# A change to a kernel

A Trainium2 kernel in raw Bass. Each change is traced through the code before it is run; then its result is given, and at the end why.

## The inputs

From the reference program:

~~~python
kernel_name = 'mk_xattn_ffn_d1_seqx_r8_09ea27'
~~~

The reference program's inputs, by name, type and shape:

~~~text
x: float32 [16, 64, 256]
ctx_2048: float32 [16, 64, 256]
L0_xattn_w: float32 [256]
L0_xattn_u: float32 [256]
L0_ffn_gate_w: float32 [256, 32]
L0_ffn_w_gate: float32 [32, 256, 96]
L0_ffn_w_up: float32 [32, 256, 96]
L0_ffn_w_down: float32 [32, 96, 256]
~~~

## The kernel

This version passes the check below. Parts that the changes do not touch are left out, as marked.

~~~python
from contextlib import ExitStack
import concourse.bass as bass
from concourse import mybir
F32 = mybir.dt.float32
F32R = mybir.dt.float32r
BF16 = mybir.dt.bfloat16
ALU = mybir.AluOpType
ACT = mybir.ActivationFunctionType
AX = mybir.AxisListType
P = 128
TOP = 8
EPS = 1e-5
LIMIT = 60.0
class Chain:
    def __init__(self, engine, sem):
        self.engine, self.sem, self.count, self.turn = engine, sem, 0, None
    def add(self, instruction):
        self.count += 1
        instruction.then_inc(self.sem, 1)
        return self.count if self.turn is None else self.turn * self.per_turn + self.count
    def wait(self, value):
        self.engine.wait_ge(self.sem, value)
    def link(self, instruction):
        self.wait(self.add(instruction))
# ... lines 25 to 30 left out
class Unit:
    def __init__(self, n, tile, tiles, slot, norms, capped, by_log=False):
        self.n, self.tile, self.tiles, self.slot = n, tile, tiles, slot
        self.first_norm, self.second_norm = norms or (None, None)
        self.capped = capped
# ... lines 36 to 38 left out
def program(nc, x, ctx_in, decay, bonus, gate_w, w_gate, w_up, w_down, out):
    NB, S, C = x.shape
    E, _, INTER = w_gate.shape
    T = NB * S
    TILES = T // P
    HALF = T // 2
    HT = TILES // 2
    KT = C // P
    BPT = P // S
    NT = 2
    CAP = 2 * (T * TOP // E)
    FT = E * INTER // P
    EG = 4
    GT = EG * INTER // P
    GF = EG * INTER
    QI = P // EG
    GROUPS = E // EG
    assert GT * P == GF and GT * QI == INTER and CAP >= HALF and KT == 2 and GROUPS % 2 == 0
    PART = KT * GF
    assert PART == GT * C
    xt = x.rearrange("b s c -> (b s) c").rearrange("(n p) c -> p n c", p=P)
    ct = ctx_in.rearrange("b s c -> (b s) c").rearrange("(n p) c -> p n c", p=P)
# ... lines 61 to 63 left out
    wd_dram = w_down.rearrange("e (j q) c -> e q j c", q=QI)
    with ExitStack() as stack:
        def sb(name, shape, dt=F32):
            return stack.enter_context(nc.sbuf_tensor(name, shape, dt))
        def sem(name):
            return stack.enter_context(nc.semaphore(name))
        ident = sb("ident", [P, P])
        ident_bf = sb("ident_bf", [P, P], BF16)
# ... lines 72 to 79 stand in the diff
        bonus_sb = sb("bonus_sb", [P, KT])
        near = sb("near", [P, KT])
        shrink = sb("shrink", [P, KT])
        shift = sb("shift", [P, KT])
        gain = sb("gain", [P, KT])
        factors = [sb(f"factors{i}", [P, n * BPT * KT, S]) for i, n in enumerate((NT, 1))]
        gate_sb = sb("gate_sb", [P, KT, E])
        gate_hi = sb("gate_hi", [P, KT, E], F32R)
        gate_lo = sb("gate_lo", [P, KT, E], F32R)
        x_sb = sb("x_sb", [P, TILES, C])
        ctx_sb = sb("ctx_sb", [P, HT, C])
        ctx_tile = sb("ctx_tile", [P, 1, C])
# ... lines 92 to 98 stand in the diff
        def norm_sets(name, shape):
            return [sb(f"{name}{i}", shape(n)) for i, n in enumerate((NT, NT, 1, 1))]
        PAIRS = BPT * KT
        stats, mv = norm_sets("stats", lambda n: [P, n, 6]), norm_sets("mv", lambda n: [P, n, 2])
        var, rstd = norm_sets("var", lambda n: [P, n]), norm_sets("rstd", lambda n: [P, n])
        neg_mean, offset = norm_sets("neg_mean", lambda n: [P, n]), norm_sets("offset", lambda n: [P, n])
        normed = norm_sets("normed", lambda n: [P, n, C])
        keys = sets("keys", lambda n: [P, n * PAIRS, S])
        state = sets("state", lambda n: [P, 2, n * PAIRS, S])
# ... lines 108 to 151 stand in the diff
        ctx_landed, tile_landed = [sem(f"ctx_landed{i}") for i in range(2)], sem("tile_landed")
        small_landed, gate_landed = sem("small_landed"), sem("gate_landed")
# ... lines 154 to 160 stand in the diff
        var_ready, rstd_ready = sem("var_ready"), sem("rstd_ready")
        k_normed, k_turned, v_turned = sem("k_normed"), sem("k_turned"), sem("v_turned")
        weights_ready, keys_ready, den_ready, inv_ready = sem("weights_ready"), sem("keys_ready"), sem("den_ready"), sem("inv_ready")
# ... lines 164 to 173 stand in the diff
        LATER = HT
        def later(n):
            return Unit(n, n + 2, 1, 2, (n * 2, n * 2 + 1), True)
        early = Unit(2, HT, 1, 2, (2, 5), True, by_log=True)
        first_routed = [Unit(n, NT * n, NT, n, None, False) for n in range(2)]
        early_routed = Unit(2, HT, 1, 2, None, True)
        def later_routed(n):
            return Unit(n, n + 2, 1, 2, None, True)
        ROUTED = 2 + LATER
        TURNS = GROUPS // 2
        STEPS = GROUPS * GT
        TURN_STEPS = 2 * GT
        def raw_parts(slot, part):
            r = raw[slot][:, part, :]
            if part < 2:
                return r.rearrange("p (n j q) -> p j n q", j=GT, q=QI)
            return r
        def split_view(w, slot, part):
            v = w[slot][:, part, :]
            if part < 2:
                return v.rearrange("p (j n q) -> p j n q", j=GT, q=QI)
            return v
        def up_weight(w, slot, part, k, j):
            at = (j * KT + k) * P
            return w[slot][:, part, at:at + P]
        def down_weight(w, slot, j):
            return w[slot][:, 2, j * C:(j + 1) * C]
        block = stack.enter_context(nc.Block())
        @block.sync
        def _(sp):
            sp.dma_start(x_sb[:, 0:1, :], xt[:, 0:1, :]).then_inc(x_landed[0], 16)
# ... lines 205 to 237 stand in the diff
                sp.dma_start(ot[:, tiles, :], x1[:, tiles, :]).then_inc(out_stored, 16)
            sp.wait_ge(out_stored, 64)
        @block.gpsimd
        def _(pool):
            pool.sem_inc(t_lo_ready, 1)
# ... lines 243 to 249 stand in the diff
            pool.affine_select(out=ident[:], in_=ident[:], compare_op=ALU.not_equal, fill=1.0, base=0,
                               pattern=[[-1, P]], channel_multiplier=1).then_inc(consts_ready, 1)
            pool.affine_select(out=ident_bf[:], in_=ident_bf[:], compare_op=ALU.not_equal, fill=1.0, base=0,
# ... lines 253 to 261 stand in the diff
                if not isinstance(group, int) or group >= 2:
                    pool.wait_ge(down_done, (group - 1) * GT + 2)
                pool.tensor_tensor(split_view(wlo, slot, part), raw_parts(slot, part),
                                   split_view(whi, slot, part).bitcast(F32), ALU.subtract).then_inc(w_lo_ready, 1)
            pool.wait_ge(consts_ready, 2)
            def power(u, norm):
                pool.wait_ge(var_ready, norm + 1)
                row = u.norm_slot(norm)
                chain.link(pool.tensor_tensor(rstd[row][:], var[row][:], neg_half[:, 0:u.tiles], ALU.pow))
                pool.tensor_tensor(offset[row][:], neg_mean[row][:], rstd[row][:], ALU.mult).then_inc(rstd_ready, 1)
            def keep_low(u):
                pool.wait_ge(h_lo_ready, u.n + 1)
                pool.tensor_copy(h_lo[:, :, bass.ds(u.tile * P, P)], tile_lo[:].bitcast(F32)).then_inc(h_lo_kept, 1)
            for u in (*first_units, early):
                power(u, u.first_norm)
            for part in range(3):
                split_low(0, part, 0)
            for u in first_units:
                power(u, u.second_norm)
            def product_low(n, k):
                pool.wait_ge(t_hi_ready, n + 2)
                pool.wait_ge(down_done, n + 1)
                pool.tensor_tensor(t_lo[k % 2][:], t_sb[:], t_hi[k % 2][:].bitcast(F32), ALU.subtract).then_inc(t_lo_ready, 1)
            def turn(half, it, front, back, final=False):
                for k in range(TURN_STEPS):
                    if not final or k < TURN_STEPS - 1:
                        product_low(it * TURN_STEPS + (half * STEPS + k), k)
# ... lines 289 to 292 left out
                    ahead = k // GT + 1
                    if ahead == 1 or not final:
                        split_low(ahead % 2, k % GT, it * 2 + (half * GROUPS + ahead))
# ... lines 296 to 298 left out
            with pool.Fori(0, TURNS - 2) as again:
                chain.enter(again, 2)
                turn(0, again + 1, later(again + 4), later(again + 3))
            chain.leave(TURNS - 2)
            turn(0, TURNS - 1, None, later(TURNS + 1))
            with pool.Fori(0, TURNS - 1) as it:
                turn(1, it, None, None)
            turn(1, TURNS - 1, None, None, final=True)
        @block.scalar
        def _(act):
            act.dma_start(x_sb[:, 1:NT, :], xt[:, 1:NT, :]).then_inc(x_landed[0], 16)
            act.dma_start(decay_sb[:], decay.rearrange("(p k) -> p k", k=KT)).then_inc(small_landed, 16)
            act.dma_start(bonus_sb[:], bonus.rearrange("(p k) -> p k", k=KT)).then_inc(small_landed, 16)
            act.dma_start(ctx_sb[:, 0:NT, :], ct[:, 0:NT, :]).then_inc(ctx_landed[0], 16)
# ... lines 313 to 315 left out
            chain = Chain(act, act_chain)
            def decay_factors(n, table):
                act.wait_ge(small_landed, 32)
                act.wait_ge(zeroed, 1)
                for k in range(KT):
                    rows = table[:, k * n * BPT:(k + 1) * n * BPT, 1:]
                    nc.scalar.activation(rows, rows, ACT.Exp, bias=decay_sb[:, k:k + 1]).then_inc(factors_ready, 1)
# ... lines 323 to 325 left out
            def exps(u):
                act.wait_ge(k_turned if u.slot < 2 else v_turned, u.n + 1)
                per = u.tiles * BPT
                for to in (keys[u.slot], den_ps[u.slot]):
                    for k in range(KT):
                        rows = slice(k * per, (k + 1) * per)
                        last = nc.scalar.activation(to[:, rows, :], den_ps[u.slot][:, rows, :], ACT.Exp, bias=shift[:, k:k + 1])
                    if to is keys[u.slot]:
                        last.then_inc(weights_ready, 1)
                last.then_inc(keys_ready, 1)
            def norm_apply(u, src, ready, norm):
                act.wait_ge(rstd_ready, norm + 1)
                row = u.norm_slot(norm)
                for t in range(u.tiles):
                    tile = u.tile + t
                    last = nc.scalar.activation(normed[row][:, t, :], src[:, bass.ds(tile, 1), :] if u.slot == 2 else src[:, tile, :],
                                                ACT.Identity, bias=offset[row][:, t:t + 1], scale=rstd[row][:, t:t + 1])
                last.then_inc(ready, 1)
            def norm_x(u):
                act.wait_ge(x_landed[u.slot], 32 if u.slot == 0 else 16)
                norm_apply(u, x_sb, k_normed, u.first_norm)
            def norm_h(u):
                norm_apply(u, x1, h_normed, u.second_norm)
            def invert(u):
# ... lines 350 to 358 stand in the diff
                fr = h_ps[u.slot][:, 0:KT * cols].rearrange("p (k t) -> p k t", k=KT)
                if u.slot < 2:
                    at = u.tile * P
                    nc.scalar.activation(h_hi[:, :, at:at + cols], fr, ACT.Copy).then_inc(h_hi_ready, 1)
                else:
                    nc.scalar.activation(tile_hi[:], fr, ACT.Copy).then_inc(h_hi_ready, 1)
                    act.wait_ge(h_hi_ready, u.n + 1)
                    nc.scalar.activation(h_hi[:, :, bass.ds(u.tile * P, P)], tile_hi[:].bitcast(F32), ACT.Copy)
            def route_exps(u):
                act.wait_ge(max_ready, u.n + 1)
                for t in range(u.tiles):
                    at = wts[u.slot][:, t, :]
# ... lines 371 to 379 stand in the diff
                nc.scalar.activation(table_out[:], table_in[:], ACT.Silu).then_inc(silu_fetched, 1)
            def split_high(slot, part, group):
                act.wait_ge(raw_landed[slot], group * 40 + (80 - slot * 40))
                if not isinstance(group, int) or group >= 2:
                    act.wait_ge(down_done, (group - 1) * GT + 2)
                nc.scalar.activation(split_view(whi, slot, part), raw_parts(slot, part), ACT.Copy).then_inc(w_hi_ready, 1)
            nc.scalar.preload_act_table_set("natural_log_exp_and_others")
            norm_x(first_units[0])
            decay_factors(NT, factors[0])
# ... lines 389 to 393 left out
            decay_factors(1, factors[1])
            act.wait_ge(gate_landed, 16)
            nc.scalar.activation(gate_hi[:], gate_sb[:], ACT.Copy).then_inc(gate_hi_ready, 1)
            invert(first_units[0])
            exps(early)
            for part in range(2):
# ... lines 400 to 406 stand in the diff
                take_h(u)
            invert(early)
            for u in first_routed:
                route_exps(u)
# ... lines 411 to 417 stand in the diff
                act.wait_ge(down_done, n + 1)
                nc.scalar.activation(t_hi[k % 2][:], t_sb[:], ACT.Copy).then_inc(t_hi_ready, 1)
            def turn(half, it, front, back, routed, before=None, first_turn=False, final=False):
                def first_step():
                    if first_turn:
                        for u in first_routed:
                            take_route(u)
                    elif before:
# ... lines 426 to 430 left out
                def all_exps():
                    if front:
                        exps(front)
                    route_exps(routed)
                    fetch_silu(it * 2)
                beside = {0: first_step, 1: norms, 2: lambda: take_h(back), 3: all_exps}
                if not front:
                    beside[5] = lambda: take_route(routed)
                if half == 0 and not first_turn:
                    fetch_silu(it * 2 - 1)
                for k in range(TURN_STEPS):
                    step(it * TURN_STEPS + (half * STEPS + k), k, beside.get(k) if half == 0 else None)
                    ahead = k // GT + 1
                    if ahead == 1 or not final:
                        split_high(ahead % 2, k % GT, it * 2 + (half * GROUPS + ahead))
            turn(0, 0, later(3), early, early_routed, first_turn=True)
            with act.Fori(1, TURNS - 1) as it:
                turn(0, it, later(it + 3), later(it + 2), later_routed(it + 2), later_routed(it + 1))
            turn(0, TURNS - 1, None, later(TURNS + 1), later_routed(TURNS + 1), later_routed(TURNS))
            with act.Fori(0, TURNS - 1) as it:
                turn(1, it, None, None, None)
            turn(1, TURNS - 1, None, None, None, final=True)
        @block.tensor
        def _(pe):
            def turn_kv(u):
                if u is first_units[0]:
                    pe.wait_ge(consts_ready, 1)
# ... lines 458 to 460 left out
                else:
                    pe.wait_ge(tile_landed, (u.n - 1) * 16)
                    if u is not early:
                        pe.wait_ge(h_normed, u.n)
                    context = ctx_tile[:]
                for to, src, turned in ((k_ps[u.slot], normed[u.slot][:], k_turned), (v_ps[u.slot], context, v_turned)):
                    if turned is v_turned and u.slot < 2:
                        pe.wait_ge(ctx_landed[u.slot], 16)
                    for t in range(u.tiles):
                        rows = src[:, t, :].rearrange("p (c k) -> p k c", k=KT)
                        for k in range(KT):
                            at = (k * u.tiles + t) * P
                            last = nc.tensor.transpose(to[:, at:at + P], rows[:, k, :], ident[:])
                    last.then_inc(turned, 1)
            def turn_mixed(u):
                pe.wait_ge(mixed_ready, u.n + 1)
                for t in range(u.tiles):
                    for k in range(KT):
                        at = (t * KT + k) * P
                        last = nc.tensor.transpose(mixed_ps[u.slot][:, at:at + P],
                                                   mixed[u.slot][:, (k * u.tiles + t) * P:(k * u.tiles + t + 1) * P], ident[:])
                last.then_inc(mixed_turned, 1)
            def turn_h(u):
                pe.wait_ge(h_normed, u.n + 1)
                if u.slot == 2:
                    pe.wait_ge(route_ready, u.n)
                    if u is early:
                        pe.wait_ge(counted, 1)
                for t in range(u.tiles):
                    rows = normed[u.norm_slot(u.second_norm)][:, t, :].rearrange("p (c k) -> p k c", k=KT)
                    for k in range(KT):
                        at = (k * u.tiles + t) * P
                        last = nc.tensor.transpose(h_ps[u.slot][:, at:at + P], rows[:, k, :], ident[:])
                last.then_inc(h_turned, 1)
            def logits(u):
                if u is first_routed[0]:
# ... lines 497 to 499 left out
                for t in range(u.tiles):
                    if u.slot < 2:
                        cols = slice((u.tile + t) * P, (u.tile + t + 1) * P)
                        hi, lo = h_hi[:, :, cols], h_lo[:, :, cols]
# ... lines 504 to 506 left out
                    for n, (a, b, k) in enumerate(terms):
                        last = nc.tensor.matmul(logits_ps[u.slot][:, t * E:(t + 1) * E], a[:, k, :], b[:, k, :],
                                                start=(n == 0), stop=(n == len(terms) - 1))
                last.then_inc(logits_ready, 1)
            def first_counts():
                pe.wait_ge(mask_ready, 2)
                pe.wait_ge(consts_ready, 2)
                chosen = [mask[slot][:, t, :] for slot in range(2) for t in range(NT)]
                for n, m in enumerate(chosen):
                    last = nc.tensor.matmul(first_counts_ps, ones_bf[:], m, start=(n == 0), stop=(n == len(chosen) - 1))
                last.then_inc(ranks_ready, 1)
            def ranks(u):
# ... lines 519 to 537 stand in the diff
                terms = [(w, h, k) for k in range(KT) for w, h in ((whi, h_hi), (whi, h_lo), (wlo, h_hi))]
                for i, (w, h, k) in enumerate(terms):
# ... lines 540 to 549 stand in the diff
                    pe.wait_ge(w_lo_ready, group * 3 + 3)
                pe.wait_ge(t_hi_ready, n + 2)
                def product(t, a, b, stop=False):
                    return nc.tensor.matmul(y_tile(t), a[odd][:, t * P:(t + 1) * P], down_weight(b, slot, j), start=False, stop=stop)
                for t in range(HT):
                    product(t, t_hi, whi)
                    product(t, t_hi, wlo)
                pe.wait_ge(t_lo_ready, n + 2)
                for t in range(HT):
                    last = product(t, t_lo, whi, last_step and t % NT == NT - 1)
                    if last_step and t == NT - 1:
                        last.then_inc(y_ready, 1)
                last.then_inc(down_done, 1)
            def keep_clock(count):
                for i in range(count):
                    nc.tensor.matmul(bank[7][:], zeros_bf[:, 0:P], zeros_bf[:], start=(i == 0), stop=(i == count - 1))
            def start_sums():
                for m in range(KT):
                    nc.tensor.matmul(y_ps[m][:], zeros_bf[:, 0:P], zeros_bf[:], start=True, stop=False)
            def turn(half, it, front, back, routed, first_turn=False, last_turn=False):
                for k in range(TURN_STEPS):
# ... lines 571 to 587 stand in the diff
                        project(n + 1, 1, 0, 0, 0, GROUPS)
                    if back and k == 1:
                        turn_h(back)
                    if front and k == 1:
                        turn_kv(front)
                    if back and k == 2:
                        logits(routed)
                    if front and k == 5:
                        turn_mixed(front)
                    if k > 0:
                        down(n - 1, (k - 1) // GT, (k - 1) % GT, (k - 1) % 2, it * 2 + (half * GROUPS + (k - 1) // GT))
                    elif not first_turn:
                        down(n - 1, 1, GT - 1, 1, None)
# ... lines 601 to 611 stand in the diff
            for u in (*first_units, early):
                turn_kv(u)
            pe.wait_ge(inv_ready, 1)
            keep_clock(7)
            turn_mixed(first_units[0])
            turn_mixed(first_units[1])
            keep_clock(12)
            turn_h(first_units[0])
            turn_h(first_units[1])
            logits(first_routed[0])
            logits(first_routed[1])
            project(0, 0, 0, 0, 0, 0)
# ... lines 624 to 630 stand in the diff
            with pe.Fori(1, TURNS - 1) as it:
                turn(0, it, later(it + 3), later(it + 2), later_routed(it + 2))
            turn(0, TURNS - 1, None, later(TURNS + 1), later_routed(TURNS + 1), last_turn=True)
            down(STEPS - 1, 1, GT - 1, 1, None, last_step=True)
            turn(1, 0, None, None, None, first_turn=True)
            with pe.Fori(1, TURNS - 1) as it:
                turn(1, it, None, None, None)
            turn(1, TURNS - 1, None, None, None, last_turn=True)
            down(2 * STEPS - 1, 1, GT - 1, 1, None, last_step=True)
        @block.vector
        def _(dve):
            dve.sem_inc(t1_ready, 1)
            dve.sem_inc(t_ready, 1)
            chain = Chain(dve, dve_chain)
            link = chain.link
# ... lines 646 to 648 left out
            link(nc.vector.memset(table_in[:], 0.0))
            def settle():
                dve.sem_inc(settled, 1)
            def link_settled(instruction):
                chain.link(instruction)
                settle()
            def norm_stats(src, *units):
                rows = [u.norm_slot(u.first_norm if src is x_sb else u.second_norm) for u in units]
                for u, row in zip(units, rows):
# ... lines 658 to 660 left out
                for u, row in zip(units, rows):
                    for t in range(u.tiles):
                        last = nc.vector.bn_aggr(mv[row][:, t, :], stats[row][:, t, :])
                link(last)
                for u, row in zip(units, rows):
                    nc.vector.tensor_scalar(neg_mean[row][:], mv[row][:, :, 0], -1.0, None, ALU.mult)
                    nc.vector.tensor_scalar(var[row][:], mv[row][:, :, 1], EPS, None, ALU.add).then_inc(var_ready, 1)
# ... lines 668 to 670 left out
            def bonus_parts():
                dve.wait_ge(small_landed, 32)
                nc.vector.tensor_scalar(near[:], bonus_sb[:], LIMIT, -LIMIT, ALU.min, ALU.max)
                link(nc.vector.tensor_scalar(shrink[:], bonus_sb[:], -1.0, 0.0, ALU.mult, ALU.min))
# ... lines 675 to 679 left out
            def sums(u):
# ... lines 681 to 684 left out
                link(nc.vector.tensor_scalar(by_row(mixed[s])[:, :, 0:1], p[:, :, 0:1], -1.0 if u.by_log else 1.0, None, ALU.mult))
                dve.wait_ge(weights_ready, u.n + 1)
                weighed = chain.add(nc.vector.tensor_tensor(p, keys[s][:], p, ALU.mult))
                dve.wait_ge(keys_ready, u.n + 1)
                dve.wait_ge(factors_ready, KT if s < 2 else 2 * KT + 1)
                q_done = chain.add(nc.vector.tensor_tensor_scan(flat(state[s][:, 1]), flat(by_decay), flat(q), 0.0, ALU.mult, ALU.add))
                chain.wait(weighed)
                p_done = chain.add(nc.vector.tensor_tensor_scan(flat(state[s][:, 0]), flat(by_decay), flat(p), 0.0, ALU.mult, ALU.add))
                return q_done, p_done
            def fractions(u, q_done, p_done):
# ... lines 695 to 698 left out
                for now, before, done in (den, num) if s < 2 else (num, den):
                    chain.wait(done)
                    for k in range(KT):
                        rows = slice(k * per, (k + 1) * per)
                        last = nc.vector.scalar_tensor_tensor(out=now[:, rows, 1:], in0=now[:, rows, 1:], scalar=gain[:, k:k + 1],
                                                              in1=before[:, rows, 0:S - 1], op0=ALU.mult, op1=ALU.add)
                    if u.by_log and done is q_done:
                        last.then_inc(den_ready, 1)
                    else:
                        latest = chain.add(last)
                return latest
            def invert(u, done):
                chain.wait(done)
                link(nc.vector.reciprocal(inv[u.slot][:], den_ps[u.slot]))
# ... lines 713 to 719 left out
            def mix(u):
                s = u.slot
                inverse = inv[s][:]
                if u.by_log:
                    dve.wait_ge(inv_ready, u.n + 1)
                    link(nc.vector.tensor_tensor(den_ps[s], den_ps[s], inverse, ALU.mult))
                    link(nc.vector.scalar_tensor_tensor(out=inverse, in0=den_ps[s], scalar=2.0, in1=inverse,
                                                        op0=ALU.subtract, op1=ALU.mult))
                nc.vector.tensor_tensor(by_row(mixed[s])[:, :, 1:], num_ps[s][:, :, 1:], inverse[:, :, 1:],
                                        ALU.mult).then_inc(mixed_ready, 1)
            def add_mixed(*units):
                for u in units:
                    dve.wait_ge(mixed_turned, u.n + 1)
                    for t in range(u.tiles):
                        y = mixed_ps[u.slot][:, t * C:(t + 1) * C].rearrange("p (k c) -> p c k", k=KT)
                        last = nc.vector.tensor_tensor(x1[:, u.tile + t, :].rearrange("p (c k) -> p c k", k=KT),
                                                       x_sb[:, u.tile + t, :].rearrange("p (c k) -> p c k", k=KT), y,
                                                       ALU.subtract if u.by_log else ALU.add)
                link_settled(last)
                norm_stats(x1, *units)
            def h_low(u):
                dve.wait_ge(h_hi_ready, u.n + 1)
                cols = slice(u.tile * P, (u.tile + u.tiles) * P) if u.slot < 2 else None
                fr = h_ps[u.slot][:, 0:KT * u.tiles * P].rearrange("p (k t) -> p k t", k=KT)
                hi, lo = (h_hi[:, :, cols], h_lo[:, :, cols]) if u.slot < 2 else (tile_hi[:], tile_lo[:])
                nc.vector.tensor_tensor(lo, fr, hi.bitcast(F32), ALU.subtract).then_inc(h_lo_ready, 1)
            def largest(u):
                dve.wait_ge(logits_ready, u.n + 1)
                n = slice(0, u.tiles)
                nc.vector.tensor_reduce(neg_max[u.slot][:, n], wts[u.slot], AX.X, ALU.max, negate=True).then_inc(max_ready, 1)
            def choose(u):
                dve.wait_ge(expd_ready, u.n + 1)
                settle()
                n = slice(0, u.tiles)
                for t in range(u.tiles):
                    last = nc.vector.max(top[u.slot][:, t, :], wts[u.slot][:, t, :])
                link_settled(last)
                for t in range(u.tiles):
                    nc.vector.match_replace(out=replaced[u.slot][:, t, :], in_to_replace=top[u.slot][:, t, :],
                                            in_values=wts[u.slot][:, t, :], imm_value=-1.0)
# ... lines 760 to 784 stand in the diff
            for u in first_units:
                stats_x(u)
            bonus_parts()
            recur(first_units[0])
            stats_x(early)
            recur(first_units[1])
# ... lines 791 to 794 left out
            in_hand = sums(early)
            dve.wait_ge(gate_hi_ready, 1)
            nc.vector.tensor_tensor(gate_lo[:], gate_sb[:], gate_hi[:].bitcast(F32), ALU.subtract).then_inc(gate_ready, 1)
            h_low(first_units[0])
            fractions(early, *in_hand)
            h_low(first_units[1])
# ... lines 801 to 816 stand in the diff
                dve.wait_ge(t_lo_ready, n + 1)
                nc.vector.tensor_tensor(t_sb[:], u_ps(k)[:], t1_sb[:], ALU.mult).then_inc(t_ready, 1)
            def turn(half, it, front, back, routed):
                beside = {0: [(add_mixed, back), (stats_x, front)], 2: [(h_low, back), (largest, routed)],
                          3: [(choose, routed), (begin_sums, front)], 4: [(end_sums, front)],
                          5: [(mix, front), (weigh, routed)]}
                if not front:
# ... lines 824 to 834 stand in the diff
                        dve.wait_ge(y_ready, half + 1)
                    else:
                        dve.wait_ge(down_done, (half + 1) * STEPS + 2)
                    for t in range(q * NT, (q + 1) * NT):
                        rows = x1[:, half * HT + t, :]
                        last = nc.vector.tensor_tensor(rows, rows, y_tile(t), ALU.add)
                    last.then_inc(out_ready, 1)
            turn(0, 0, later(3), early, early_routed)
            with dve.Fori(0, TURNS - 2) as again:
                chain.enter(again, LINKS)
                turn(0, again + 1, later(again + 4), later(again + 3), later_routed(again + 3))
            chain.leave(TURNS - 2)
            turn(0, TURNS - 1, None, later(TURNS + 1), later_routed(TURNS + 1))
            add_output(0)
            turn(1, 0, None, None, None)
            with dve.Fori(1, TURNS) as it:
                turn(1, it, None, None, None)
            dve.wait_ge(t_hi_ready, 2 * STEPS + 1)
            dve.wait_ge(t_lo_ready, 2 * STEPS)
            dve.wait_ge(down_done, 2 * STEPS)
            nc.vector.tensor_tensor(t_lo[1][:], t_sb[:], t_hi[1][:].bitcast(F32), ALU.subtract).then_inc(t_lo_ready, 1)
# ... lines 856 to 876 left out
~~~

## The check

Each version is built for the chip and then run in the instruction-level simulator with its race detector on. The run must end, and the outputs must be finite and agree with the reference within bounds. A version can fail by a data race, a semaphore race, a deadlock, NaN or inf, wrong values, a read of memory that it has not written, or a refusal by the build. The simulator fills memory that was never written with NaN and refuses most reads of bytes that still belong to an earlier tile.

## Change 1, to the kernel above

~~~diff
--- before.py
+++ after.py
@@ -72,8 +72,6 @@
         ones_bf = sb("ones_bf", [P, P], BF16)
         earlier = sb("earlier", [P, P], BF16)
         zeros_bf = sb("zeros_bf", [P, HALF], BF16)
-        expert3 = sb("expert3", [3 * E, E], BF16)
-        spread = sb("spread", [3 * E, E, QI], BF16)
         table_in, table_out = sb("table_in", [P, 1]), sb("table_out", [P, 1])
         neg_half = sb("neg_half", [P, HT])
         decay_sb = sb("decay_sb", [P, KT])
@@ -92,7 +90,7 @@
         x1 = sb("x1", [P, TILES, C])
         h_hi = sb("h_hi", [P, KT, T], F32R)
         h_lo = sb("h_lo", [P, KT, T], F32R)
-        route = sb("route", [3 * E, T], BF16)
+        route = sb("route", [E, T])
         counts = sb("counts", [P, E])
         def sets(name, shape, dt=F32):
             return [sb(f"{name}{i}", shape(n), dt) for i, n in enumerate((NT, NT, 1))]
@@ -108,44 +106,41 @@
         inv = sets("inv", lambda n: [P, n * PAIRS, S])
         mixed = sets("mixed", lambda n: [P, KT * n * P])
         replaced = sets("replaced", lambda n: [P, n, E])
-        first_rest = [sb(f"first_rest{i}", [P, NT, E]) for i in range(2)]
         rank = sb("rank", [P, 1, E])
         top, neg_max = sets("top", lambda n: [P, n, TOP]), sets("neg_max", lambda n: [P, n])
         top_sum = sets("top_sum", lambda n: [P, 2, n])
         mask = sets("mask", lambda n: [P, n, E], BF16)
-        parts = sets("parts", lambda n: [P, n, 3 * E], BF16)
+        chosen = sets("chosen", lambda n: [P, n, E])
         tile_hi = sb("tile_hi", [P, KT, P], F32R)
         tile_lo = sb("tile_lo", [P, KT, P], F32R)
         raw = [sb(f"raw{i}", [P, 3, PART]) for i in range(2)]
         whi = [sb(f"whi{i}", [P, 3, PART], F32R) for i in range(2)]
         wlo = [sb(f"wlo{i}", [P, 3, PART], F32R) for i in range(2)]
-        s_sb = sb("s_sb", [P, HALF])
+        w_sb = [sb(f"w_sb{i}", [P, HALF]) for i in range(2)]
         t1_sb = sb("t1_sb", [P, HALF])
         t_sb = sb("t_sb", [P, HALF])
         t_hi = [sb(f"t_hi{i}", [P, HALF], F32R) for i in range(2)]
         t_lo = [sb(f"t_lo{i}", [P, HALF], F32R) for i in range(2)]
         bank = [stack.enter_context(nc.psum_tensor(f"bank{i}", [P, 512], F32)) for i in range(8)]
-        y_ps, w_ps = bank[0:2], bank[4]
-        ring = (bank[2], bank[3], bank[6])
+        y_ps = bank[0:2]
+        ring = (bank[2], bank[3], bank[6], bank[4])
         def g_ps(k):
-            return ring[2 * k % 3]
+            return ring[2 * k % 4]
         def u_ps(k):
-            return ring[(2 * k + 1) % 3]
+            return ring[(2 * k + 1) % 4]
         k_ps = [bank[0], bank[2], bank[5]]
         mixed_ps = k_ps
         v_ps = [bank[1], bank[3], bank[5][:, 256:512]]
         h_ps = [bank[1], bank[3], bank[7]]
-        logits_ps = [bank[0][:, 0:NT * E], bank[4][:, 0:NT * E], bank[7][:, 256:256 + E]]
+        logits_ps = [bank[0][:, 0:NT * E], bank[1][:, 0:NT * E], bank[7][:, 256:256 + E]]
         first_counts_ps = bank[7][:, 0:E]
         ranks_ps = bank[7][:, 288:288 + 2 * E]
-        parts_ps = [*(bank[i][:, 256:256 + NT * P // 2].bitcast(BF16) for i in (0, 4)),
-                    bank[7][:, 384:384 + P // 2].bitcast(BF16)]
+        chosen_ps = [*(bank[i][:, 256:256 + NT * P] for i in range(2)), bank[7][:, 384:384 + P]]
         def pairs(ps, n):
             return ps[:, 0:n * PAIRS * S].rearrange("p (b s) -> p b s", s=S)
         den_ps = [pairs(ps, n) for ps, n in zip(k_ps, (NT, NT, 1))]
         num_ps = [pairs(ps, n) for ps, n in zip(v_ps, (NT, NT, 1))]
         wts = [ps.rearrange("p (n e) -> p n e", e=E) for ps in logits_ps]
-        rest = [*first_rest, bank[7][:, 448:448 + E].rearrange("p (n e) -> p n e", e=E)]
         def y_tile(t):
             return y_ps[t // NT][:, t % NT * C:(t % NT + 1) * C]
         x_landed = [sem(f"x_landed{i}") for i in range(3)]
@@ -154,7 +149,7 @@
         raw_landed = [sem(f"raw_landed{i}") for i in range(2)]
         out_stored = sem("out_stored")
         pool_chain, dve_chain, act_chain = sem("pool_chain"), sem("dve_chain"), sem("act_chain")
-        consts_ready, settled, tables_ready = sem("consts_ready"), sem("settled"), sem("tables_ready")
+        consts_ready, settled = sem("consts_ready"), sem("settled")
         zeroed, shift_ready, factors_ready = sem("zeroed"), sem("shift_ready"), sem("factors_ready")
         silu_fetched = sem("silu_fetched")
         gate_hi_ready, gate_ready = sem("gate_hi_ready"), sem("gate_ready")
@@ -164,10 +159,11 @@
         mixed_ready, mixed_turned = sem("mixed_ready"), sem("mixed_turned")
         h_normed, h_turned, h_hi_ready, h_lo_ready = sem("h_normed"), sem("h_turned"), sem("h_hi_ready"), sem("h_lo_ready")
         logits_ready, max_ready, expd_ready = sem("logits_ready"), sem("max_ready"), sem("expd_ready")
-        mask_ready, ranks_ready, parts_ready, parts_turned, route_ready = sem("mask_ready"), sem("ranks_ready"), sem("parts_ready"), sem("parts_turned"), sem("route_ready")
+        mask_ready, ranks_ready, chosen_ready, chosen_turned, route_ready = sem("mask_ready"), sem("ranks_ready"), sem("chosen_ready"), sem("chosen_turned"), sem("route_ready")
         h_lo_kept, counted = sem("h_lo_kept"), sem("counted")
         w_hi_ready, w_lo_ready = sem("w_hi_ready"), sem("w_lo_ready")
-        w_turned, g_ready, u_ready, down_done = sem("w_turned"), sem("g_ready"), sem("u_ready"), sem("down_done")
+        w_landed = [sem(f"w_landed{i}") for i in range(2)]
+        g_ready, u_ready, down_done = sem("g_ready"), sem("u_ready"), sem("down_done")
         s_ready, t1_ready, t_ready, t_hi_ready, t_lo_ready = sem("s_ready"), sem("t1_ready"), sem("t_ready"), sem("t_hi_ready"), sem("t_lo_ready")
         y_ready, out_ready = sem("y_ready"), sem("out_ready")
         first_units = [Unit(n, NT * n, NT, n, (n, n + 3), False, by_log=True) for n in range(2)]
@@ -205,33 +201,40 @@
             sp.dma_start(x_sb[:, NT:2 * NT, :], xt[:, NT:2 * NT, :]).then_inc(x_landed[1], 16)
             sp.dma_start(ctx_sb[:, NT:2 * NT, :], ct[:, NT:2 * NT, :]).then_inc(ctx_landed[1], 16)
             sp.dma_start(x_sb[:, HT:, :], xt[:, HT:, :]).then_inc(x_landed[2], 16)
-            def load(slot, group):
-                experts = bass.ds(group * EG, EG)
+            def load(n):
+                slot, group = n % 2, n % GROUPS
+                experts = slice(group * EG, (group + 1) * EG)
                 for part, w in ((0, wg_dram), (1, wu_dram)):
                     sp.dma_start(raw[slot][:, part, :].rearrange("p (k e i) -> p k e i", k=KT, e=EG),
                                  w[:, :, experts, :]).then_inc(raw_landed[slot], 16)
                 for j in range(GT):
                     sp.dma_start(raw[slot][:, 2, j * C:(j + 1) * C], wd_dram[experts, :, j, :]).then_inc(raw_landed[slot], 16)
-            sp.dma_start(ctx_tile[:], ct[:, HT:HT + 1, :]).then_inc(tile_landed, 16)
-            load(0, 0)
-            load(1, 1)
+            def reload(n):
+                sp.wait_ge(w_hi_ready, (n - 1) * 3)
+                sp.wait_ge(w_lo_ready, (n - 1) * 3)
+                load(n)
+            def spread(n):
+                half, group, slot = n // GROUPS, n % GROUPS, n % 2
+                sp.wait_ge(route_ready, ROUTED if half else 2)
+                if n >= 2:
+                    sp.wait_ge(t1_ready, (n - 1) * GT + 1)
+                rows = route[group * EG:(group + 1) * EG, None, half * HALF:(half + 1) * HALF]
+                sp.dma_start(w_sb[slot][:], rows.to_broadcast([EG, QI, HALF])).then_inc(w_landed[slot], 16)
             def load_context(n):
                 sp.wait_ge(v_turned, n)
-                sp.dma_start(ctx_tile[:], ct[:, bass.ds(n + 2, 1), :]).then_inc(tile_landed, 16)
-            def reload(half, slot, it, group):
-                done = it * 6 + (half * GROUPS + slot + 1) * 3
-                sp.wait_ge(w_hi_ready, done)
-                sp.wait_ge(w_lo_ready, done)
-                load(slot, group)
-            for half in range(2):
-                with sp.Fori(0, TURNS - 1) as it:
-                    if half == 0:
-                        load_context(it + 3)
-                    for slot in range(2):
-                        reload(half, slot, it, it * 2 + (2 + slot))
-                if half == 0:
-                    for slot in range(2):
-                        reload(half, slot, TURNS - 1, slot)
+                sp.dma_start(ctx_tile[:], ct[:, n + 2:n + 3, :]).then_inc(tile_landed, 16)
+            sp.dma_start(ctx_tile[:], ct[:, HT:HT + 1, :]).then_inc(tile_landed, 16)
+            load(0)
+            load(1)
+            load_context(3)
+            reload(2)
+            spread(0)
+            for n in range(1, 2 * GROUPS):
+                spread(n)
+                if n + 2 < 2 * GROUPS:
+                    reload(n + 2)
+                if n in (2, 4):
+                    load_context(n // 2 + 3)
             for quarter in range(4):
                 sp.wait_ge(out_ready, quarter + 1)
                 tiles = slice(quarter * NT, (quarter + 1) * NT)
@@ -243,7 +246,6 @@
             chain = Chain(pool, pool_chain)
             pool.memset(ident[:], 0.0)
             pool.memset(ident_bf[:], 0.0)
-            pool.memset(expert3[:], 0.0)
             pool.memset(zeros_bf[:], 0.0)
             pool.memset(ones_bf[:], 1.0)
             chain.link(pool.memset(earlier[:], 1.0))
@@ -253,9 +255,6 @@
                                pattern=[[-1, P]], channel_multiplier=1)
             pool.affine_select(out=earlier[:], in_=earlier[:], compare_op=ALU.is_gt, fill=0.0, base=0,
                                pattern=[[1, P]], channel_multiplier=-1)
-            for part in range(3):
-                chain.link(pool.affine_select(out=expert3[:], in_=expert3[:], compare_op=ALU.not_equal, fill=1.0,
-                                              base=-part * E, pattern=[[-1, E]], channel_multiplier=1))
             pool.memset(neg_half[:], -0.5).then_inc(consts_ready, 1)
             def split_low(slot, part, group):
                 pool.wait_ge(w_hi_ready, group * 3 + part + 1)
@@ -350,9 +349,6 @@
                 act.wait_ge(den_ready, u.n + 1)
                 chain.link(nc.scalar.activation(inv[u.slot][:], den_ps[u.slot], ACT.Ln))
                 nc.scalar.activation(inv[u.slot][:], inv[u.slot][:], ACT.Exp, scale=-1.0).then_inc(inv_ready, 1)
-            def spread_experts():
-                act.wait_ge(consts_ready, 2)
-                nc.scalar.activation(spread[:], expert3[:, :, None].to_broadcast([3 * E, E, QI]), ACT.Copy).then_inc(tables_ready, 1)
             def take_h(u):
                 act.wait_ge(h_turned, u.n + 1)
                 cols = u.tiles * P
@@ -371,9 +367,9 @@
                     last = nc.scalar.activation(at, at, ACT.Exp, bias=neg_max[u.slot][:, t:t + 1])
                 last.then_inc(expd_ready, 1)
             def take_route(u):
-                act.wait_ge(parts_turned, u.n + 1)
+                act.wait_ge(chosen_turned, u.n + 1)
                 cols = u.tiles * P
-                fr = parts_ps[u.slot][0:3 * E, 0:cols]
+                fr = chosen_ps[u.slot][0:E, 0:cols]
                 nc.scalar.activation(route[:, bass.ds(u.tile * P, cols)], fr, ACT.Copy).then_inc(route_ready, 1)
             def fetch_silu(n):
                 act.wait_ge(silu_fetched, n + 1)
@@ -400,7 +396,6 @@
                 split_high(0, part, 0)
             invert(first_units[1])
             split_high(0, 2, 0)
-            spread_experts()
             for u in first_units:
                 norm_h(u)
             for u in first_units:
@@ -411,7 +406,7 @@
             def step(n, k, between=None):
                 act.wait_ge(g_ready, n + 1)
                 act.wait_ge(t1_ready, n + 1)
-                nc.scalar.activation(s_sb[:], g_ps(k)[:], ACT.Silu).then_inc(s_ready, 1)
+                nc.scalar.activation(g_ps(k)[:], g_ps(k)[:], ACT.Silu).then_inc(s_ready, 1)
                 if between:
                     between()
                 act.wait_ge(t_ready, n + 2)
@@ -519,19 +514,21 @@
                 pe.wait_ge(mask_ready, u.n + 1)
                 nc.tensor.matmul(ranks_ps[:, 0:E], earlier[:], mask[u.slot][:, 0, :], start=True, stop=True)
                 nc.tensor.matmul(ranks_ps[:, E:2 * E], ones_bf[:], mask[u.slot][:, 0, :], start=True, stop=True).then_inc(ranks_ready, 1)
-            def turn_parts(u):
-                pe.wait_ge(parts_ready, u.n + 1)
-                to = parts_ps[u.slot]
+            def turn_chosen(u):
+                if u.capped:
+                    pe.wait_ge(chosen_ready, u.n - 1)
+                else:
+                    pe.wait_ge(mask_ready, u.n + 1)
+                to = chosen_ps[u.slot]
                 for t in range(u.tiles):
-                    last = nc.tensor.transpose(to[0:3 * E, t * P:(t + 1) * P], parts[u.slot][:, t, :], ident_bf[:])
-                last.then_inc(parts_turned, 1)
-            def project(n, half, part, slot, j, group):
+                    last = nc.tensor.transpose(to[0:E, t * P:(t + 1) * P], chosen[u.slot][:, t, :], ident[:])
+                last.then_inc(chosen_turned, 1)
+            def project(n, half, part, slot, k, group):
                 tokens = slice(half * HALF, (half + 1) * HALF)
-                ps, ready = ((g_ps(j), g_ready), (u_ps(j), u_ready))[part]
-                if part == 0 and (not isinstance(n, int) or n >= 2):
-                    pe.wait_ge(t_ready, n)
-                elif part == 1 and (not isinstance(n, int) or n >= 1):
-                    pe.wait_ge(s_ready, n)
+                j = k % GT
+                ps, ready = ((g_ps(k), g_ready), (u_ps(k), u_ready))[part]
+                if not isinstance(n, int) or n >= 2:
+                    pe.wait_ge((t1_ready, t_ready)[part], n)
                 if j == 0:
                     pe.wait_ge(w_hi_ready, group * 3 + (part + 1))
                     pe.wait_ge(w_lo_ready, group * 3 + (part + 1))
@@ -540,10 +537,6 @@
                     last = nc.tensor.matmul(ps[:], up_weight(w, slot, part, k, j), h[:, k, tokens],
                                             start=(i == 0), stop=(i == len(terms) - 1))
                 last.then_inc(ready, 1)
-            def weights(n, half, group):
-                pe.wait_ge(t1_ready, n + 1)
-                nc.tensor.matmul(w_ps[:], spread[:].rearrange("p e i -> p (e i)")[:, bass.ds(group * P, P)],
-                                 route[:, half * HALF:(half + 1) * HALF], start=True, stop=True).then_inc(w_turned, 1)
             def down(n, slot, j, odd, group, last_step=False):
                 if j == 0:
                     pe.wait_ge(w_hi_ready, group * 3 + 3)
@@ -571,17 +564,11 @@
                     n = it * TURN_STEPS + (half * STEPS + k)
                     slot, j = k // GT, k % GT
                     if half or not first_turn or k:
-                        project(n, half, 1, slot, j, it * 2 + (half * GROUPS + slot))
-                    if first_turn and k == 0:
-                        pe.wait_ge(route_ready, ROUTED if half else 2)
-                        if half == 0:
-                            pe.wait_ge(tables_ready, 1)
-                    if j == 0:
-                        weights(n, half, it * 2 + slot)
+                        project(n, half, 1, slot, k, it * 2 + (half * GROUPS + slot))
                     if half == 0 and first_turn and k == 0:
                         pass
                     elif k < TURN_STEPS - 1 or not last_turn:
-                        project(n + 1, half, 0, (k + 1) // GT % 2, (k + 1) % GT,
+                        project(n + 1, half, 0, (k + 1) // GT % 2, (k + 1) % TURN_STEPS,
                                 it * 2 + (half * GROUPS + (k + 1) // GT))
                     elif half == 0:
                         pe.wait_ge(h_lo_kept, LATER)
@@ -601,11 +588,13 @@
                     else:
                         if half:
                             pe.wait_ge(out_ready, 2)
+                        else:
+                            pe.wait_ge(route_ready, 2)
                         start_sums()
                     if back and k == 3:
                         ranks(routed)
                     if back and k == (5 if front else 4):
-                        turn_parts(routed)
+                        turn_chosen(routed)
             pe.sem_inc(down_done, 2)
             pe.wait_ge(consts_ready, 1)
             keep_clock(10)
@@ -624,7 +613,7 @@
             project(0, 0, 1, 0, 0, 0)
             project(1, 0, 0, 0, 1, 0)
             for u in first_routed:
-                turn_parts(u)
+                turn_chosen(u)
             first_counts()
             turn_mixed(early)
             turn(0, 0, later(3), early, early_routed, first_turn=True)
@@ -760,25 +749,20 @@
                 link(nc.vector.reduce_sum(top_sum[u.slot][:, 0, n], top[u.slot][:, n, :], AX.X))
                 nc.vector.reciprocal(top_sum[u.slot][:, 1, n], top_sum[u.slot][:, 0, n])
                 link(nc.vector.tensor_scalar(mask[u.slot][:, n, :], replaced[u.slot][:, n, :], 0.0, None, ALU.is_lt))
+                to = wts if u.capped else chosen
                 for t in range(u.tiles):
-                    last = nc.vector.scalar_tensor_tensor(out=wts[u.slot][:, t, :], in0=wts[u.slot][:, t, :],
+                    last = nc.vector.scalar_tensor_tensor(out=to[u.slot][:, t, :], in0=wts[u.slot][:, t, :],
                                                           scalar=top_sum[u.slot][:, 1, t:t + 1], in1=mask[u.slot][:, t, :],
                                                           op0=ALU.mult, op1=ALU.mult)
                 last.then_inc(mask_ready, 1)
                 dve.wait_ge(mask_ready, u.n + 1)
             def weigh(u):
                 s, n = u.slot, slice(0, u.tiles)
-                if u.capped:
-                    dve.wait_ge(ranks_ready, u.n)
-                    link(nc.vector.tensor_tensor(rank[:, 0, :], ranks_ps[:, 0:E], counts[:], ALU.add))
-                    link(nc.vector.scalar_tensor_tensor(out=wts[s][:, n, :], in0=rank[:, n, :], scalar=float(CAP),
-                                                        in1=wts[s][:, n, :], op0=ALU.is_lt, op1=ALU.mult))
-                    link(nc.vector.tensor_tensor(counts[:], counts[:], ranks_ps[:, E:2 * E], ALU.add))
-                part = [parts[s][:, n, i * E:(i + 1) * E] for i in range(3)]
-                link(nc.vector.tensor_copy(part[0], wts[s][:, n, :]))
-                link(nc.vector.tensor_tensor(rest[s][:, n, :], wts[s][:, n, :], part[0], ALU.subtract))
-                link(nc.vector.tensor_copy(part[1], rest[s][:, n, :]))
-                nc.vector.tensor_tensor(part[2], rest[s][:, n, :], part[1], ALU.subtract).then_inc(parts_ready, 1)
+                dve.wait_ge(ranks_ready, u.n)
+                nc.vector.tensor_tensor(rank[:, 0, :], ranks_ps[:, 0:E], counts[:], ALU.add)
+                link(nc.vector.tensor_tensor(counts[:], counts[:], ranks_ps[:, E:2 * E], ALU.add))
+                nc.vector.scalar_tensor_tensor(out=chosen[s][:, n, :], in0=rank[:, n, :], scalar=float(CAP),
+                                               in1=wts[s][:, n, :], op0=ALU.is_lt, op1=ALU.mult).then_inc(chosen_ready, 1)
             def count_first():
                 dve.wait_ge(ranks_ready, 1)
                 nc.vector.tensor_copy(counts[:], first_counts_ps).then_inc(counted, 1)
@@ -801,16 +785,15 @@
             largest(first_routed[0])
             choose(first_routed[0])
             largest(first_routed[1])
-            weigh(first_routed[0])
             choose(first_routed[1])
-            weigh(first_routed[1])
             mix(early)
             count_first()
-            def step(n, k, group):
-                dve.wait_ge(w_turned, group + 1)
+            def step(n, k, spreads):
+                slot = k // GT
+                dve.wait_ge(w_landed[slot], spreads * 16)
                 dve.wait_ge(s_ready, n + 1)
                 dve.wait_ge(t_ready, n + 1)
-                nc.vector.tensor_tensor(t1_sb[:], w_ps[:], s_sb[:], ALU.mult).then_inc(t1_ready, 1)
+                nc.vector.tensor_tensor(t1_sb[:], g_ps(k)[:], w_sb[slot][:], ALU.mult).then_inc(t1_ready, 1)
                 dve.wait_ge(t1_ready, n + 2)
                 dve.wait_ge(u_ready, n + 1)
                 dve.wait_ge(t_hi_ready, n + 1)
@@ -824,11 +807,11 @@
                     beside[4] = [(weigh, routed)]
                     del beside[5]
                 for k in range(TURN_STEPS):
-                    step(it * TURN_STEPS + (half * STEPS + k), k, it * 2 + (half * GROUPS + k // GT))
+                    step(it * TURN_STEPS + (half * STEPS + k), k, it + (half * TURNS + 1))
                     for stage, u in beside.get(k, []):
                         if u:
                             stage(u)
-            LINKS = 21
+            LINKS = 16
             def add_output(half):
                 for q in range(2):
                     if q == 0:
~~~

### Trace

**1. Hunks.**
- `expert3`, `spread`, `first_rest`, `parts`, `s_sb`, `w_ps`, `rest` are removed. `route` becomes fp32 [E, T]. `chosen` and `w_sb[0..1]` are added.
- The ring becomes banks 2, 3, 6, 4. `logits_ps[1]` moves to bank 1. `chosen_ps` sits in banks 0/1 [256:512] and bank 7 [384:512].
- Semaphores: `tables_ready` and `w_turned` go, `parts_*` become `chosen_*`, `w_landed[2]` is added.
- SP is unrolled into `load`, `reload`, `spread` (broadcast DMA) and `load_context`.
- Pool loses the `expert3` setup.
- ACT: `spread_experts` goes, `take_route` reads `chosen_ps`, Silu runs in place on `g_ps(k)`.
- PE: `turn_chosen`, new `project` waits, `weights` removed, `route_ready` wait moved to `start_sums`.
- DVE: `choose` output, shorter `weigh`, two `weigh` calls dropped, `step` reads `w_sb`, `LINKS` 16.

**2. Sizes.** A bank holds 512 fp32, so HALF = 512, T = 1024, HT = 4, ROUTED = 6. The last unit `later(TURNS + 1)` is tile 7, so n = 5, TURNS = 4, GROUPS = 8, E = 32. `k % GT` names three parts, so GT = 3, TURN_STEPS = 6, STEPS = 24. SBUF grows by about 2 KiB.

**3. Ring.** Even k gives g = bank 2, u = bank 3; odd k gives g = bank 6, u = bank 4. Both 6 and 24 are even, so parity follows n across turns and halves. `ps` and `j` are formed before the loop rebinds `k`.
Can PE overwrite a bank still in use? `t1_ready` and `t_ready` start at 1, so step m leaves m+2.
- g(n) waits `t1_ready` ≥ n, meaning t1(n−2) has read that bank, itself after `s_ready`.
- u(n) waits `t_ready` ≥ n, meaning t(n−2) is done.
- n = 2 waits 2, n = 24 (`project(n + 1, 1, 0, 0, 0, GROUPS)`) waits 24, n = 47 waits 47.
- u(1) has no wait and goes to bank 4, which has no other user now.

Silu follows `g_ready` n+1 and t1 follows `s_ready` n+1, so PE, ACT and DVE take each g bank in turn.

**4. The dropped waits on PE.** Formerly g(n+1) waited for t(n−1); now it waits for t1(n−1). On DVE both follow the side work of step n−2. On ACT, s(n−1) follows t_hi(n−2), so the same ACT progress is implied. `down(n-1)` still waits `t_lo_ready` n+1. The half-1 `route_ready` wait guarded PE's read of `route`, which has moved to SP along with the wait.

**5. Banks 0 and 1 in the prologue.** Bank 1 is also `h_ps[0]`, read by `take_h` and `h_low`. Does `logits(first_routed[1])` land on those reads? `h_low` follows `h_hi_ready` and produces `h_lo`, which `logits(first_routed[0])` consumes earlier on PE. The wait itself lies in the omitted lines 497–499.
After that the chain runs `logits_ready`, `max_ready`, `expd_ready`, `mask_ready`. `turn_chosen` waits `mask_ready` 1 for bank 0 and 2 for bank 1, incremented by the last reader of `wts`. `take_route` waits `chosen_turned` n+1. `start_sums` zeroes both banks only after `pe.wait_ge(route_ready, 2)`, so the transposed weights are copied out first.

**6. Bank 7.** The capped units' columns are h 0:256, logits 256:288, ranks 288:352, chosen 384:512, with no overlap among these. Capped units n = 2..5 raise `chosen_ready` to 1..4, matching `u.n - 1`. The increment sits on the last DVE reader of the bank. The next `turn_h` waits `route_ready` ≥ u.n. `chosen[2]` is rewritten only after a later `ranks_ready`, raised by a matmul behind the transpose; the Trainium skill (PSUM) states that matmuls complete in program order.

**7. `weigh`.** `rank` is written without a link, then `link(... counts ...)`, then `rank` is read. The Trainium skill (VectorE) warns that a same-engine read after write is stale, and says a semaphore or one intervening op removes it; both stand here. `rank`'s add comes before the update in program order, so in value it takes the old counts as before. Each op has at most one PSUM input. The capped `weigh` had 6 links and has 1: 21 − 5 = 16, which agrees with `LINKS`.

**8. The broadcast DMA.** The source takes partitions 4g..4g+3 from dim 0, with a step-0 dim of 32 and 512 contiguous columns. The Trainium skill (DMA) allows a repeated source and forbids only a repeated destination; `w_sb` names each element once. It is SBUF to SBUF, fp32 on both sides, so no cast is asked of SP. Destination partition e·32+q matches `wd_dram` "e q j c".
Who writes `route`? Columns 0:512 come from the two first `take_route` calls (`route_ready` 2), and 512:1024 from units 2..5 (6). Half-0 spreads read columns that the later copies do not touch.

**9. `w_sb` slots.** `spread(n)` waits `t1_ready` ≥ 3(n−1)+1.
- n = 2 waits 4, meaning steps 0–2 (group 0, slot 0) are read.
- n = 8 waits 22, n = 15 waits 43 (steps to 41, group 13).

DVE waits (it + 4·half + 1)·16: 16 in turn 0, 80 for n = 8 and 9, 128 at the end. Each semaphore has one DMA in flight, because the next is issued only after readers that waited for the full count.

**10. SP order: a cycle?**
- `reload(n)` waits 3(n−1): 3 for n = 2, as before. Load 8 brings `raw_landed[0]` to 400 = 8·40+80.
- `spread(0)` needs ACT's `first_step`, which follows Silu(0) and needs only `g_ready`, the initial `t1_ready` and `chosen_turned`.
- `reload(3)` needs steps 0–2, which `spread(0)` feeds. `reload(4)` needs steps 3–5, which `spread(1)` feeds.
- `load_context(4)` follows `reload(4)` and is first needed at turn 1, k = 1 (`tile_landed` 48). `spread(4)` waits on steps 6–8 and is issued after it.
- `load_context(5)` follows `reload(6)` (end of turn 1) and is needed in turn 2 (64).
- `spread(8)` needs `route_ready` 6, raised inside ACT step 23 after `weigh` at DVE k = 4; both depend only on spreads up to 7.
- The stores now follow `spread(15)`; `x1` is not rewritten, and no engine waits on them earlier.

Every wait is met by work issued before it.

**11. Values.** fp32 weights replace the three bf16 parts, and t1 is still silu × weight. The fp32 transposes write a 4-byte dtype, [128, 32] to [32, 128]. `y_ps` still opens with `start=True`.

**12. Weighing.** No fault follows from the printed lines. The riskiest new access is the broadcast DMA between `route` and `w_sb`, closed by `sp.wait_ge(route_ready, ROUTED if half else 2)`, `sp.wait_ge(t1_ready, (n - 1) * GT + 1)` and `dve.wait_ge(w_landed[slot], spreads * 16)`. The version is expected to pass.

Verdict before the run: it passes the check (chance of passing: 82 in 100).

### Result

The version passed the check.

## Why change 1 passed

A near version failed with a data race:

~~~text
PsumBankConflict: PSUM bank conflict (core 0): PE WRITE(bank7) and the earlier DVE READ(bank7) both use PSUM bank 7, partitions 0-31, and nothing orders them: the earlier instruction is DVE instruction #137 and engine PE is only synchronized with DVE instructions through #136.
Prior Instruction I-2802 : DVE TensorTensor out=[dt.float32@counts_set:[[32, 128], [1, 32]]] in=[dt.float32@counts_set:[[32, 128], [1, 32]], dt.float32@bank7_set+320:[[512, 128], [1, 32]]] op=AluOpType.add  update:S[dve_chain]++1
[cut]
~~~

From that version to this one:

~~~diff
--- before.py
+++ after.py
@@ -760,8 +760,8 @@
                 s, n = u.slot, slice(0, u.tiles)
                 dve.wait_ge(ranks_ready, u.n)
-                link(nc.vector.tensor_tensor(rank[:, 0, :], ranks_ps[:, 0:E], counts[:], ALU.add))
+                nc.vector.tensor_tensor(rank[:, 0, :], ranks_ps[:, 0:E], counts[:], ALU.add)
+                link(nc.vector.tensor_tensor(counts[:], counts[:], ranks_ps[:, E:2 * E], ALU.add))
                 nc.vector.scalar_tensor_tensor(out=chosen[s][:, n, :], in0=rank[:, n, :], scalar=float(CAP),
                                                in1=wts[s][:, n, :], op0=ALU.is_lt, op1=ALU.mult).then_inc(chosen_ready, 1)
-                link(nc.vector.tensor_tensor(counts[:], counts[:], ranks_ps[:, E:2 * E], ALU.add))
             def count_first():
                 dve.wait_ge(ranks_ready, 1)
@@ -812,5 +812,5 @@
                         if u:
                             stage(u)
-            LINKS = 17
+            LINKS = 16
             def add_output(half):
                 for q in range(2):
~~~

The tightest place is PSUM bank 7 in `weigh`. There DVE reads `ranks_ps` (columns 288:352) and `wts[2]` (256:288), and PE's `turn_chosen` then transposes into `chosen_ps[2]` (384:512, partitions 0 to 31) once `pe.wait_ge(chosen_ready, u.n - 1)` passes. The columns are disjoint, but the message reports the conflict by bank and partitions, not by column, so a semaphore must order them.

In the near version `link(nc.vector.tensor_tensor(counts[:], counts[:], ranks_ps[:, E:2 * E], ALU.add))` stood after the instruction that raises `chosen_ready`. The message names that add: I-2802, output `counts_set`, input `bank7_set+320` (288 + 32), DVE instruction #137, with PE synchronized only through #136. The PE write is cut from the message; the code identifies it: #136, the instruction just ahead of the add, raises `chosen_ready`, and the PE instruction behind that wait is the transpose in `turn_chosen`, which writes partitions 0-31 of bank 7.

This version moves the add ahead, so `.then_inc(chosen_ready, 1)` sits on the last DVE read of bank 7, and the one `link` also covers the read of `rank`; one link fewer takes `LINKS` from 17 to 16. Before the change the add was linked ahead of the instruction that raised `parts_ready`, which protected it. A run on a chip: not run.

The trace in hindsight. One number is false: step 2 says that SBUF grows by about 2 KiB, but `route` (+2048 bytes), `w_sb` in place of `s_sb` (+2048) and `chosen` (+640), less `spread` (2048), `parts` (960), `first_rest` (512) and `expert3` (64), come to 1152 bytes per partition; the verdict did not depend on it. Step 6 decided it: "The increment sits on the last DVE reader of the bank" is the property whose absence failed the near version, and step 7 recounted `LINKS` as 21 − 5 = 16. Step 5 rested on left-out lines, the waits at the head of `logits`; step 10 rested in part on the left-out lines of the Pool turn. In the simulator the result settles that the build accepts the broadcast DMA from `route`, that bank 1 is free for `logits_ps[1]`, and that the unrolled SP order has no cycle.

To carry over. When a stage is shortened and the semaphore increment that releases a PE write into a shared PSUM bank moves to another instruction, check that no DVE or ACT access to that bank and quadrant follows the increment, even at other columns.
